# A change to a kernel

A Trainium2 kernel in raw Bass. Each change is traced through the code before it is run; then its result is given, and at the end why.

## The inputs

From the reference program:

~~~python
kernel_name = 'mk_gnn_preln_d2_gnn_r8_3218f6'
~~~

The reference program's inputs, by name, type and shape:

~~~text
x: float32 [2500, 512]
src: int32 [40000]
dst: int32 [40000]
L0_gnn_weight: float32 [512, 512]
L0_gnn_bias: float32 [512]
L1_gnn_Wq: float32 [2, 512, 512]
L1_gnn_bq: float32 [2, 512]
L1_gnn_Wk: float32 [2, 512, 512]
L1_gnn_Wv: float32 [2, 512, 512]
L1_gnn_Wo: float32 [2, 512, 512]
L1_gnn_bo: float32 [2, 512]
L1_gnn_W1: float32 [2, 256, 512]
L1_gnn_b1: float32 [2, 256]
L1_gnn_W2: float32 [2, 512, 256]
L1_gnn_b2: float32 [2, 512]
L1_gnn_g1: float32 [2, 512]
L1_gnn_beta1: float32 [2, 512]
L1_gnn_g2: float32 [2, 512]
L1_gnn_beta2: float32 [2, 512]
L1_gnn_ln_g: float32 [512]
L1_gnn_ln_b: float32 [512]
~~~

## The kernel

This version passes the check below. Parts that the changes do not touch are left out, as marked.

~~~python
from contextlib import ExitStack
import concourse.bass as bass
from concourse import mybir
F32 = mybir.dt.float32
F16 = mybir.dt.float16
BF16 = mybir.dt.bfloat16
I32 = mybir.dt.int32
U32 = mybir.dt.uint32
U16 = mybir.dt.uint16
ALU = mybir.AluOpType
ACT = mybir.ActivationFunctionType
AXX = mybir.AxisListType.X
N = 2500
E = 40000
D = 512
H = 8
DH = D // H
# ... lines 18 to 20 left out
SCALING = float(DH) ** -0.5
P = 125
NT = N // P
FC = D // 128
HC = FF // 128
BANK = 512
EP = 125
NCOL = E // EP
GC = 2
NG = NCOL // GC
GE = GC * EP
# ... lines 32 to 48 stand in the diff
NCH = N // CH
KC = 500
SB = 3
TB = 3
HEAD0 = 6
NKC = N // KC
BPC = KC // P
UNITS = NT * H
LAG = 3
PROBS = 3
BY_DMA = (0, 2, 4)
BY_PE = tuple(k for k in range(NKC) if k not in BY_DMA)
HIGH_BY = {0: "POOL", 2: "POOL", 4: "ACT"}
LOW_BY = {0: "POOL", 2: "POOL", 4: "POOL"}
PB = 2
STAGES = 3
ACROSS = 4
# ... lines 66 to 74 left out
def apart(engine, waits_met):
    engine.sem_inc(waits_met, 1)
CUTS = ((0, 112), (112, 125))
BOTH = 16 * len(CUTS)
def load_rows(engine, tile, rows, landed):
    for p0, p1 in CUTS:
        engine.dma_start(tile[p0:p1], rows[p0:p1]).then_inc(landed, 16)
# ... lines 82 to 85 left out
    def __init__(self, engine, semaphore, base=0):
        self.engine, self.semaphore, self.base, self.n = engine, semaphore, base, 0
    def done(self, instruction):
        instruction.then_inc(self.semaphore, 1)
        self.n += 1
    def wait(self, but=0):
        self.engine.wait_ge(self.semaphore, self.base + self.n - but)
def gnn_kernel(nc, x, src_cols, dst_cols, src_runs, dst_runs, w0, bias0, wq, wk, wv, wo, w1, w2,
               vectors, lng, lnb, out):
    top = ExitStack()
    def sem(name):
        return top.enter_context(nc.semaphore(name))
    def dram(name, shape, dt):
        return nc.dram_tensor(name, shape, dt, kind="Internal").ap()
    def psum(ctx, name, shape, dt=F32):
        return ctx.enter_context(nc.psum_tensor(name, shape, dt))
    def sb(ctx, name, shape, dt=F32):
        return ctx.enter_context(nc.sbuf_tensor(name, shape, dt))
    counts = dram("counts", [TABLE, 1], U16)
# ... lines 105 to 112 left out
    with top:
        identity = sb(top, "identity", [128, 128])
        eps_col = sb(top, "eps_col", [128, 1])
        consts_ready = sem("consts_ready")
        dve_steps = sem("dve_steps")
        waits_met = sem("waits_met")
        xt = sb(top, "xt", [128, FC, N])
        vec = sb(top, "vec", [128, 30])
        keys = sb(top, "keys", [128, H, N], F16)
        values = sb(top, "values", [P, H, NT, 2 * DH], F16)
        first_heads, last_heads, straight = sem("first_heads"), sem("last_heads"), sem("straight")
        front(nc, sem, psum, sb, locals())
        transformer(nc, sem, psum, sb, locals())
def front(nc, sem, psum, sb, g):
    x, w0, bias0, xt = g["x"], g["w0"], g["bias0"], g["xt"]
    src_cols, dst_cols, src_runs, dst_runs = g["src_cols"], g["dst_cols"], g["src_runs"], g["dst_runs"]
    counts, bias_rows, x1_rows = g["counts"], g["bias_rows"], g["x1_rows"]
    pair_flat, deg_flat = g["pair_flat"], g["deg_flat"]
    identity, eps_col, consts_ready = g["identity"], g["eps_col"], g["consts_ready"]
    vec, q_tiles, k_heads, v_heads = g["vec"], g["q_tiles"], g["k_heads"], g["v_heads"]
    keys, values = g["keys"], g["values"]
    first_heads, last_heads, straight = g["first_heads"], g["last_heads"], g["straight"]
    XR = 4
    STAGED = NT - 1
    APART = 17
    dve_steps, waits_met = g["dve_steps"], g["waits_met"]
# ... lines 139 to 149 stand in the diff
        hw_rooms = (keys[0:P, H // 2:H, :].rearrange("p h n -> p (h n)")[:, 0:2 * 9 * D].bitcast(F32),
                    values[:, H // 2:H, :, :].rearrange("p h t e -> p (h t e)").bitcast(F32))
        hw_tiles = [room.rearrange("p (t d) -> p t d", d=D)[:, t, :] for room, n in zip(hw_rooms, (9, 10)) for t in range(n)]
        hw_tiles.append(sb(ctx, "hw_last", [P, D])[:, :])
        def hw(t):
            return hw_tiles[t]
        norm = sb(ctx, "norm", [P, NT])
        cell = sb(ctx, "cell", [EP, NCOL], U32)
        count = sb(ctx, "count", [EP, NCOL], U16)
        needed_i = sb(ctx, "needed_i", [1, NT], I32)
# ... lines 160 to 166 stand in the diff
        x1_rstd = sb(ctx, "x1_rstd", [P, 1])
# ... lines 168 to 201 stand in the diff
            deg_root = sb(first, "deg_root", [P, NT])
            stats = sb(first, "stats", [P, NT, 6])
            mv = sb(first, "mv", [P, NT, 2])
            root = sb(first, "root", [P, NT])
            rstd = sb(first, "rstd", [P, NT])
            shift = sb(first, "shift", [P, NT])
        with ExitStack() as second:
            bias = [sb(second, f"edge_bias{b}", [P, N]) for b in range(2)]
            xr = [sb(second, f"x_ring{r}", [P, D]) for r in range(XR)]
            weights = dict(wq=g["wq"], wk=g["wk"], wv=g["wv"])
            projection_weights(sb, second, weights)
            bq8 = sb(second, "bq8", [128, FC])
            qf = sb(second, "qf", [128, FC, P])
            q_both = [sb(second, f"q_both{b}", [128, FC, 2, P], F16) for b in range(2)]
            k_hi = [sb(second, f"k_hi{b}", [128, FC, P], F16) for b in range(2)]
            k_lo = [sb(second, f"k_lo{b}", [128, FC, P], F16) for b in range(2)]
# ... lines 218 to 224 stand in the diff
        turn_ps = [psum(ctx, f"turn_ps{b}", [128, BANK]) for b in range(2)]
        agg_ps = [psum(ctx, f"agg_ps{b}", [128, BANK]) for b in range(2)]
        x1_ps = psum(ctx, "x1_ps", [128, BANK])
        edges_loaded = sem("edges_loaded")
# ... lines 229 to 235 stand in the diff
        zeroed = sem("zeroed")
        ramps_ready = sem("ramps_ready")
        rows_loaded = [sem("rows_loaded0"), sem("rows_loaded1")]
# ... lines 239 to 241 left out
        cells_ready = sem("cells_ready")
        onehots_ready = sem("onehots_ready")
        onehots_used = sem("onehots_used")
        deg_ready = sem("deg_ready")
        deg_stored = sem("deg_stored")
        deg_loaded = sem("deg_loaded")
        needed_ready = sem("needed_ready")
        needed_turned = sem("needed_turned")
        variances_ready = sem("variances_ready")
        roots_ready = sem("roots_ready")
        scales_ready = sem("scales_ready")
        norm_ready = sem("norm_ready")
        h_ready = sem("h_ready")
        h_turned = sem("h_turned")
        ht_ready = sem("ht_ready")
        hw_summed = sem("hw_summed")
        hw_ready = sem("hw_ready")
        first_done = sem("first_done")
# ... lines 260 to 272 left out
        weights_loaded = sem("weights0_loaded")
# ... lines 274 to 276 left out
        q_high, k_high, v_high = sem("q0_high"), sem("k0_high"), sem("v0_high")
        q_low, k_low, v_low = sem("q0_low"), sem("k0_low"), sem("v0_low")
        qkv_stored = [sem("qkv0_stored0"), sem("qkv0_stored1")]
        QKV = 6 * 16 + BOTH
        x1_var = sem("x1_var")
        x1_rooted = sem("x1_rooted")
        x1_scaled = sem("x1_scaled")
# ... lines 284 to 289 stand in the diff
                load_rows(sp, dst_run_i[:, :], dst_runs, runs_loaded)
                load_rows(sp, src_run_i[:, :], src_runs, runs_loaded)
                load_rows(sp, dst_i[:, :], dst_cols, edges_loaded)
                load_rows(sp, src_i[:, :], src_cols, edges_loaded)
# ... lines 294 to 308 stand in the diff
                    sp.wait_ge(bias_ready, NKC * (t + 1))
                    store_rows(sp, bias_rows[t * P:(t + 1) * P, :], bias[t % 2][:, :], bias_stored[t % 2])
                def store_x1(t):
                    sp.wait_ge(x1_ready, t + 1)
                    store_rows(sp, x1_rows[:, t * D:(t + 1) * D], xr[t % XR][:, :], x1_stored[t % XR])
                def store_q(t):
                    b = t % 2
                    sp.wait_ge(q_low, t + 1)
                    for odd in range(2):
                        sp.dma_start(q_tiles[t * DH:(t + 1) * DH, :].rearrange("d (c o x) -> d o c x", o=2, c=FC)[:, odd, :, :],
                                     q_both[b][64 * odd:64 * odd + 64, :, :, :].rearrange("p c s n -> p c (s n)")
                                     ).then_inc(qkv_stored[b], 16)
                def store_k(t):
                    b = t % 2
                    sp.wait_ge(k_low, t + 1)
                    for part, tile in ((0, k_hi[b]), (1, k_lo[b])):
                        for odd in range(2):
                            rows_of = k_heads[:, t * P:(t + 1) * P].rearrange("(c o s d) n -> o s d c n", c=FC, o=2, s=2)
                            sp.dma_start(rows_of[odd, part, :, :, :], tile[64 * odd:64 * odd + 64, :, :]).then_inc(qkv_stored[b], 16)
                def store_v(t):
                    sp.wait_ge(v_low, t + 1)
                    store_rows(sp, v_heads[:, t * 2 * DH:(t + 1) * 2 * DH].rearrange("(h p) e -> p h e", h=H), v_both[t % 2][:, :, :],
                               qkv_stored[t % 2])
                def keys_back(heads, landed):
                    for h in heads:
                        sp.dma_start(keys[:, h, 0:STAGED * P], k_heads[h * 128:(h + 1) * 128, 0:STAGED * P]).then_inc(landed, 16)
# ... lines 335 to 347 left out
                def load_parts(t):
                    last_group = sp.value_load(needed_i[0:1, t:t + 1], min_val=1, max_val=NG)
# ... lines 350 to 352 left out
                    for side in range(SIDES):
                        at = slice(side * N, (side + 1) * N)
                        load_rows(sp, parts[t % 2][:, at], counts_rows[t * P:(t + 1) * P, at], parts_loaded[t % 2])
# ... lines 356 to 365 stand in the diff
                    if t >= 3:
                        store_q(t - 3)
                        store_k(t - 3)
                    store_x1(t - 2)
                    if t >= 3:
                        store_v(t - 3)
# ... lines 372 to 378 left out
                for t in range(APART, NT):
# ... lines 380 to 385 left out
                    store_q(t - 2)
                    store_k(t - 2)
                    store_v(t - 2)
                    store_bias(t - 1)
                    store_x1(t - 1)
                    load_parts(t)
                store_q(NT - 2)
                store_k(NT - 2)
                store_v(NT - 2)
                for b in range(2):
                    sp.wait_ge(qkv_stored[b], QKV * len(range(b, STAGED, 2)))
                keys_back(range(2), first_heads)
# ... lines 398 to 409 left out
                for b in range(2):
                    sp.wait_ge(bias_stored[b], BOTH * NT // 2)
                sp.wait_ge(qkv_stored[(NT - 1) % 2], QKV * (STAGED // 2) + 32)
                for r in range(XR):
                    sp.wait_ge(x1_stored[r], BOTH * NT // XR)
                sp.wait_ge(straight, 4 * 16 + BOTH)
            @block.gpsimd
            def _(pool):
                pool.memset(identity[:, :], 0.0).then_inc(consts_ready, 1)
                pool.memset(eps_col[:, :], EPS).then_inc(consts_ready, 1)
                pool.wait_ge(consts_ready, 2)
                pool.affine_select(out=identity[:, :], in_=identity[:, :], compare_op=ALU.not_equal, fill=1.0,
# ... lines 422 to 441 stand in the diff
                    for c in range(q * GC, (q + 1) * GC):
                        pool.indirect_dma_start(counts, bass.IndirectOffsetOnAxis(cell[:, c:c + 1], 0),
                                                count[:, c:c + 1], None, compute_op=ALU.add).then_inc(group_writes[n], 16)
                for n in range(SIDES):
                    pool.wait_ge(group_writes[n], 16 * GC * NG // SIDES)
                    pool.sem_inc(groups_landed, 1)
            @block.vector
            def _(dve):
# ... lines 450 to 455 stand in the diff
                        own = slice((c // GC) * GE, (c // GC + 1) * GE)
                        after = GE - EP - (c % GC) * EP
# ... lines 458 to 475 stand in the diff
                                         ALU.mult, ALU.add).then_inc(pairs_ready, 1)
                dve.wait_ge(edges_loaded, 2 * BOTH)
# ... lines 478 to 544 stand in the diff
                    steps.wait()
                    steps.done(dve.scalar_tensor_tensor(xr[r][:, :], conv[:, :], 0.0, xr[r][:, :], ALU.max, ALU.add))
                    steps.wait()
                    dve.sem_inc(x1_ready, 1)
                    steps.done(dve.bn_stats(x1_stats[:, :], xr[r][:, :]))
                    steps.wait()
# ... lines 551 to 555 left out
                    steps.wait()
                    dve.scalar_tensor_tensor(x1_shift[:, :], x1_mv[:, 0:1], -1.0, x1_rstd[:, :], ALU.mult, ALU.mult
                                             ).then_inc(x1_scaled, 1)
                def low_q(t):
                    b = t % 2
                    dve.wait_ge(q_high, t + 1)
                    dve.tensor_tensor(q_both[b][:, :, 1, :], qf[:, :, :], q_both[b][:, :, 0, :], ALU.subtract).then_inc(q_low, 1)
# ... lines 563 to 567 left out
                def low_v(t):
                    b = t % 2
                    dve.wait_ge(v_high, t + 1)
                    dve.tensor_tensor(v_both[b][:, :, DH:2 * DH], v_ps[:, :].rearrange("p (h d) -> p h d", h=H),
                                      v_both[b][:, :, 0:DH], ALU.subtract).then_inc(v_low, 1)
                def piece(k):
                    return slice(k * KC, (k + 1) * KC)
                def merge(t):
                    b = t % 2
                    dve.wait_ge(parts_loaded[b], SIDES * BOTH * (t // 2 + 1))
                    if t >= 2:
                        dve.wait_ge(bias_ready, NKC * (t - 1))
                    for k in range(NKC):
                        dve.tensor_tensor(cnt[b][:, piece(k)], parts[b][:, piece(k)], parts[b][:, N + k * KC:N + (k + 1) * KC],
                                          ALU.add).then_inc(merged, 1)
                def least(t):
                    b = t % 2
                    dve.wait_ge(merged, NKC * (t + 1))
                    if t >= 2:
                        dve.wait_ge(bias_stored[b], BOTH * (t // 2))
                    for k in range(NKC):
                        dve.tensor_scalar(bias[b][:, piece(k)], cnt[b][:, piece(k)], 1.0, None, ALU.max).then_inc(least_ready, 1)
                def mask(t):
                    b = t % 2
                    dve.wait_ge(log_ready, 2 * (t + 1))
                    for k in range(NKC):
# ... lines 594 to 599 stand in the diff
                    least(t)
                    if t >= 1:
                        low_q(t - 1)
# ... lines 603 to 615 left out
                    low_q(t)
                    low_k(t)
                    low_v(t)
# ... lines 619 to 632 stand in the diff
                act.dma_start(deg_col[:, :], deg_flat[0:N, :].rearrange("(t p) o -> p (t o)", p=P),
# ... lines 634 to 653 stand in the diff
                    if u >= 2:
                        act.wait_ge(cnt_t_used, u - 1)
                    act.copy(turned_sb[u % 2][0:P, :], turn_ps[u % 2][0:P, 0:KC]).then_inc(cnt_t_ready, 1)
                def logarithm(t):
                    act.wait_ge(least_ready, NKC * (t + 1))
                    act.activation(bias[t % 2][:, :], bias[t % 2][:, :], ACT.Ln).then_inc(log_ready, 1)
                def absent(t):
                    act.wait_ge(cnt_turned, NKC * (t + 1))
                    act.wait_ge(least_ready, NKC * (t + 1))
                    act.activation(cnt[t % 2][:, :], cnt[t % 2][:, :], ACT.Relu, bias=1.0, scale=-1.0).then_inc(log_ready, 1)
                def normalise(t):
                    act.wait_ge(x1_var, t + 1)
                    act.activation(x1_root[:, :], x1_mv[:, 1:2], ACT.Sqrt, bias=eps_col[0:P, :]).then_inc(x1_rooted, 1)
                    act.wait_ge(x1_scaled, t + 1)
                    act.activation(h[t % 2][:, :], xr[t % XR][:, :], ACT.Relu,
                                   bias=x1_shift[:, :], scale=x1_rstd[:, :]).then_inc(x1_h, 1)
                def keep_turned(t):
                    if t == 0:
                        act.wait_ge(zeroed, 16 * ZDMAS)
                    act.wait_ge(x1_turned, t + 1)
                    act.copy(xt[:, :, t * P:(t + 1) * P],
                             x1_ps[:, 0:FC * P].rearrange("p (c n) -> p c n", c=FC)).then_inc(xt_ready, 1)
                def high_q(t):
# ... lines 677 to 680 left out
                    for o in range(FC):
                        act.activation(qf[:, o, :], q_ps[:, o * P:(o + 1) * P], ACT.Identity,
                                       bias=bq8[:, o:o + 1], scale=SCALING).then_inc(q_scaled, 1)
# ... lines 684 to 730 left out
            def _(pe):
                for q in range(QP):
                    pe.wait_ge(onehots_ready, 2 * (q + 1))
                    for c in range(QC):
                        mm = pe.matmul(deg_ps[:, :], lhsT=onehot_hi[q % 2][:, c, :], rhs=onehot_lo[q % 2][:, c, :],
# ... lines 736 to 761 stand in the diff
                    pe.wait_ge(merged, u + 1)
                    if u >= 2:
                        pe.wait_ge(cnt_t_ready, u - 1)
                    for j in range(BPC):
                        at = (k * BPC + j) * P
                        mm = pe.transpose(turn_ps[u % 2][0:P, j * P:(j + 1) * P], cnt[t % 2][:, at:at + P], identity[0:P, 0:P])
                    mm.then_inc(cnt_turned, 1)
                def add(t, k):
# ... lines 770 to 773 left out
                    for j in range(BPC):
                        s = k * BPC + j
                        mm = pe.matmul(agg_ps[t % 2][0:P, :], lhsT=turned_sb[u % 2][0:P, j * P:(j + 1) * P],
                                       rhs=hw(s), start=(s == 0), stop=(s == NT - 1))
                    mm.then_inc(cnt_t_used, 1)
                def turn_x1(t):
                    pe.wait_ge(x1_h, t + 1)
                    for c in range(FC):
                        mm = pe.transpose(x1_ps[:, c * P:(c + 1) * P], h[t % 2][:, c * 128:(c + 1) * 128], identity[0:P, 0:P])
                    mm.then_inc(x1_turned, 1)
                def project(t, name, ps, summed, read, count):
# ... lines 785 to 789 left out
                    for o in range(FC):
                        for k in range(FC):
                            mm = pe.matmul(ps[:, o * P:(o + 1) * P], lhsT=weights[name][:, k, o * 128:(o + 1) * 128],
# ... lines 793 to 841 left out
        weights = ctx.enter_context(ExitStack())
# ... lines 843 to 861 left out
def load_weights(engine, g, layer, qkv_weights):
    for name in ("wq", "wk", "wv"):
        engine.dma_start(g[name + "_sb"][:, :, :].rearrange("p c d -> p (c d)"), g[name][layer * 128:(layer + 1) * 128, :]
                         ).then_inc(qkv_weights, 16)
def projections(nc, sem, psum, sb, g, layer):
    xt, keys, values, vec, q_tiles = g["xt"], g["keys"], g["values"], g["vec"], g["q_tiles"]
    wq_sb, wk_sb, wv_sb = g["wq_sb"], g["wk_sb"], g["wv_sb"]
    gain, shift = g["last_gain"], g["last_shift"]
    VB = 2
# ... lines 871 to 989 left out
    xt, keys, values, vec, q_tiles = g["xt"], g["keys"], g["values"], g["vec"], g["q_tiles"]
    bias_rows, identity, stats = g["bias_rows"], g["identity"], g["stats"]
# ... lines 992 to 996 left out
        bias = [sb(ctx, f"mask{b}", [P, N]) for b in range(2)]
# ... lines 998 to 1356 left out
    xt, vec, eps_col, stats = g["xt"], g["vec"], g["eps_col"], g["stats"]
    AHEAD = 2
# ... lines 1359 to 1361 left out
        mv = sb(ctx, "bn_mv", [128, FC, 2])
        root = sb(ctx, "bn_root", [128, FC])
# ... lines 1364 to 1499 left out
def final_norm(nc, sem, psum, sb, g):
    xt, x1, lng_sb, identity, eps_col, out = g["xt"], g["x1_back"], g["lng_sb"], g["identity"], g["eps_col"], g["out"]
    gain, shift = g["last_gain"], g["last_shift"]
    GROUP, BANKS, ROWS = 4, 8, 6
    with ExitStack() as ctx:
        rows = [sb(ctx, f"ln_rows{r}", [P, D]) for r in range(ROWS)]
        stats = sb(ctx, "ln_stats", [P, NT, 6])
        mv = sb(ctx, "ln_mv", [P, NT, 2])
        root = sb(ctx, "ln_root", [P, NT])
        rstd = sb(ctx, "ln_rstd", [P, NT])
        turn_ps = [psum(ctx, f"ln_turn{r}", [P, BANK]) for r in range(BANKS)]
# ... lines 1511 to 1594 left out
    def columns(v):
        layers, f = v.shape
        return v.reshape(layers, f // 128, 128).transpose(0, 2, 1).reshape(layers * 128, f // 128)
# ... lines 1598 to 1620 left out
~~~

## The check

Each version is built for the chip and then run in the instruction-level simulator with its race detector on. The run must end, and the outputs must be finite and agree with the reference within bounds. A version can fail by a data race, a semaphore race, a deadlock, NaN or inf, wrong values, a read of memory that it has not written, or a refusal by the build. The simulator fills memory that was never written with NaN and refuses most reads of bytes that still belong to an earlier tile. The race detector takes semaphore waits and drains, with what follows from them, as order. Queue order serves between TensorE's matmuls and transposes, except in the row-tile case below; on another engine it does not order a compute instruction's write after an earlier compute instruction's read, whatever the distance. It also counts as data races, when nothing orders them, two engines on one PSUM bank and 32-partition quadrant, reads included; two matmuls from different row tiles of one tiling mode into one bank and quadrant; and two Pool instructions in which different Q7 cores both read or both write the same 16 partitions, the cores being counted from each operand's start partition. A wait on an engine's compute instruction covers its earlier compute instructions. Most reads of SBUF or PSUM bytes last written under another tensor's name are refused, padding included.

## Change 1, to the kernel above

~~~diff
--- before.py
+++ after.py
@@ -32,17 +32,17 @@
 PER_ROW = 4
 NB = NG // PER_ROW
 BC = PER_ROW * GC
-LATER = 4096.0
-EARLY = 2
-AHEAD = 5
+LATER = 1024.0
 SIDES = 2
 ROW = SIDES * N
-SAVED = 4
+SPARE = SIDES * GE
 ZCOLS = 12216
 ZREP = 2
 ZDMAS = 8
-TABLE = 128 * ZCOLS * ZDMAS
-assert TABLE >= N * ROW + SIDES * GE
+ZCELLS = 128 * ZCOLS
+TABLE = ZCELLS * ZDMAS
+assert TABLE >= SPARE + N * ROW
+GATED = 6
 MASKED = -1.0e30
 FLOOR = -1.0e20
 CH = 250
@@ -139,11 +139,15 @@
     HI, LO = 40, 64
     QP = 8
     QC = NCOL // QP
-    HALVES = 2
-    TH = NT // HALVES
-    counts_rows = counts[0:N * ROW, :].rearrange("(n m) o -> n (m o)", m=ROW)
-    counts_flat = counts.rearrange("(p a) o -> p (a o)", p=128)
-    zeros = xt[:, :, :].rearrange("p c n -> p (c n)")[:, 0:ZCOLS // ZREP // 2]
+    LC = -(-NCOL // 128)
+    NEEDED = LC * 128
+    XPARTS = 2
+    XT = NT // XPARTS
+    LEAST_AT, NEEDED_AT = 4, 9
+    counts_rows = counts[SPARE:SPARE + N * ROW, :].rearrange("(n m) o -> n (m o)", m=ROW)
+    xt_flat = xt[:, :, :].rearrange("p c n -> p (c n)")
+    zeros = xt_flat[:, 0:ZCOLS // ZREP // 2]
+    w0_sb = xt_flat[:, ZCOLS // ZREP // 2:ZCOLS // ZREP // 2 + FC * D].rearrange("p (c d) -> p c d", c=FC)
     with ExitStack() as ctx:
         parts = [keys[0:P, 2 * b:2 * b + 2, :].rearrange("p h n -> p (h n)").bitcast(U16)[:, 0:ROW] for b in range(2)]
         cnt = [values[:, 2 * b:2 * b + 2, :, :].rearrange("p h t e -> p (h t e)").bitcast(F32)[:, 0:N] for b in range(2)]
@@ -160,7 +164,7 @@
         h = [sb(ctx, f"h{b}", [P, D]) for b in range(2)]
         turned_sb = [sb(ctx, f"turned{b}", [128, KC]) for b in range(2)]
         bias0_sb = sb(ctx, "bias0_sb", [P, D])
-        conv = sb(ctx, "conv", [P, D])
+        zeros_due_i = sb(ctx, "zeros_due_i", [1, GATED], I32)
         x1_stats = sb(ctx, "x1_stats", [P, 6])
         x1_mv = sb(ctx, "x1_mv", [P, 2])
         x1_root = sb(ctx, "x1_root", [P, 1])
@@ -168,34 +172,41 @@
         x1_shift = sb(ctx, "x1_shift", [P, 1])
         with ExitStack() as first:
             x_sb = sb(first, "x_sb", [P, NT, D])
-            room = keys[:, 0:H // 2, :].rearrange("p h n -> p (h n)")
-            w0_sb = room[:, 0:2 * FC * D].bitcast(F32).rearrange("p (c d) -> p c d", c=FC)
-            room = room[0:EP, 2 * FC * D:].bitcast(BF16)
+            room = keys[0:EP, 0:H // 2, :].rearrange("p h n -> p (h n)").bitcast(BF16)
             onehot_lo = [room[:, b * QC * LO:(b + 1) * QC * LO].rearrange("p (c w) -> p c w", w=LO) for b in range(2)]
             room = values[:, 0:H // 2, :, :].rearrange("p h t e -> p (h t e)").bitcast(BF16)
             onehot_hi = [room[:, b * QC * HI:(b + 1) * QC * HI].rearrange("p (c w) -> p c w", w=HI) for b in range(2)]
-            below = room[:, 2 * QC * HI:2 * QC * HI + TH * NCOL].rearrange("p (t c) -> p t c", t=TH)
-            earlier = sb(first, "earlier", [EP, 2 * GE - EP])
             src_i = sb(first, "src_i", [EP, NCOL], I32)
             dst_i = sb(first, "dst_i", [EP, NCOL], I32)
             digit_i = sb(first, "digit_i", [EP, 2, NCOL], I32)
             digit = sb(first, "digit", [EP, 2, NCOL], BF16)
             ramp_i = sb(first, "ramp_i", [EP, LO], I32)
             ramp = sb(first, "ramp", [EP, LO], BF16)
-            pair = sb(first, "pair", [EP, NCOL])
             spare_i = sb(first, "spare_i", [EP, NCOL], I32)
             side_i = sb(first, "side_i", [EP, NCOL], I32)
-            home = sb(first, "home", [EP, NCOL])
-            to_spare = sb(first, "to_spare", [EP, NCOL])
             group_i = sb(first, "group_i", [EP, NCOL], I32)
             src_run_i = sb(first, "src_run_i", [EP, NCOL], I32)
             dst_run_i = sb(first, "dst_run_i", [EP, NCOL], I32)
             pair_run = sb(first, "pair_run", [EP, NCOL])
+            block_i = sb(first, "block_i", [1, ZDMAS], I32)
+            block_start = sb(first, "block_start", [1, ZDMAS])
+            step16 = sb(first, "step16", [1, ZDMAS])
+            most = sb(first, "most", [1, 1])
+            reached_blocks = sb(first, "reached_blocks", [1, ZDMAS])
+            zeros_due = sb(first, "zeros_due", [1, GATED])
+            pair = sb(first, "pair", [EP, NCOL])
+            home = sb(first, "home", [EP, NCOL])
+            to_spare = sb(first, "to_spare", [EP, NCOL])
+            earlier = sb(first, "earlier", [EP, 2 * GE - EP], BF16)
             pair_row = [sb(first, f"pair_row{b}", [EP, PER_ROW * GE]) for b in range(2)]
             matches = [sb(first, f"matches{r}", [EP, GE], BF16) for r in range(2)]
-            tally = sb(first, "tally", [EP, NCOL])
+            tally = [sb(first, f"tally{b}", [EP, BC]) for b in range(2)]
             moved = sb(first, "moved", [EP, BC])
-            needed = sb(first, "needed", [EP, NT])
+            dst_f = sb(first, "dst_f", [EP, NCOL])
+            least_col = sb(first, "least_col", [128, LC])
+            tile_end_i = sb(first, "tile_end_i", [NT, 1], I32)
+            tile_end = sb(first, "tile_end", [NT, 1])
+            below = sb(first, "below", [NT, NCOL])
             needed_col = sb(first, "needed_col", [NT, 1])
             deg_sb = sb(first, "deg_sb", [HI, LO])
             deg_col = sb(first, "deg_col", [P, NT])
@@ -218,7 +229,8 @@
             v_both = [sb(second, f"v_both{b}", [P, H, 2 * DH], F16) for b in range(2)]
         with ExitStack() as first:
             deg_ps = psum(first, "deg_ps", [HI, LO])
-            needed_ps = psum(first, "needed_ps", [NT, 2 * 128])
+            needed_ps = psum(first, "needed_ps", [128, BANK])
+            least_ps = psum(first, "least_ps", [NT, BANK])
         q_ps = psum(ctx, "q_ps", [128, BANK])
         k_ps = psum(ctx, "k_ps", [128, BANK])
         v_ps = psum(ctx, "v_ps", [P, BANK])
@@ -229,7 +241,7 @@
         runs_loaded = sem("runs_loaded")
         pairs_ready = sem("pairs_ready")
         pairs_stored = sem("pairs_stored")
-        x_loaded = sem("x_loaded")
+        x_loaded = [sem(f"x_loaded{q}") for q in range(XPARTS)]
         w0_loaded = sem("w0_loaded")
         bias0_loaded = sem("bias0_loaded")
         zeros_ready = sem("zeros_ready")
@@ -284,6 +296,9 @@
         x1_h = sem("x1_h")
         x1_turned = sem("x1_turned")
         xt_ready = sem("xt_ready")
+        zero_rows = zeros.bitcast(U16).unsqueeze(1).broadcast_to([128, ZREP, ZCOLS // ZREP])
+        def zero_block(k):
+            return counts[k * ZCELLS:(k + 1) * ZCELLS, :].rearrange("(p r c) o -> p r (c o)", p=128, r=ZREP)
         with nc.Block() as block:
             @block.sync
             def _(sp):
@@ -294,15 +309,20 @@
                 sp.wait_ge(pairs_ready, 1)
                 store_rows(sp, pair_flat.rearrange("o (p c) -> (o p) c", p=EP), pair_run[:, :], pairs_stored)
                 sp.wait_ge(pairs_stored, BOTH)
-                for k in range(NB):
+                def load_pairs(k):
                     if k >= 2:
                         sp.wait_ge(rows_used, k - 1)
                     at = slice(k * PER_ROW * GE, (k + 1) * PER_ROW * GE)
                     load_rows(sp, pair_row[k % 2][:, :], pair_flat[:, at].broadcast_to([EP, PER_ROW * GE]), rows_loaded[k % 2])
+                load_pairs(0)
+                for k in range(1, ZDMAS):
+                    load_pairs(k)
+                    sp.wait_ge(zeroed, 16 * k)
+                    sp.dma_start(zero_block(k), zero_rows).then_inc(zeroed, 16)
                 sp.dma_start(bias0_sb[:, :], bias0.broadcast_to([P, D])).then_inc(bias0_loaded, 16)
                 sp.dma_start(vec[:, :], g["vectors"][0:128, :]).then_inc(vec_loaded, 16)
-                sp.wait_ge(needed_ready, 3)
-                sp.wait_ge(first_done, 1)
+                for k in range(ZDMAS, NB):
+                    load_pairs(k)
                 def load_x(t):
                     load_rows(sp, xr[t % XR][:, :], x[t * P:(t + 1) * P, :], x_back[t % XR])
                 def store_bias(t):
@@ -356,10 +376,14 @@
                 def room_for_x(t):
                     sp.wait_ge(x1_stored[t % XR], BOTH * (t // XR))
                     sp.wait_ge(x1_h, t - XR + 1)
+                sp.wait_ge(onehots_used, QP)
+                sp.wait_ge(needed_ready, 4)
+                sp.wait_ge(zeroed, 16 * ZDMAS)
                 load_parts(0)
-                load_weights(sp, weights, 0, weights_loaded)
+                sp.wait_ge(first_done, 1)
                 for t in range(XR - 1):
                     load_x(t)
+                load_weights(sp, weights, 0, weights_loaded)
                 load_parts(1)
                 for t in range(2, APART):
                     store_bias(t - 2)
@@ -422,20 +446,29 @@
                                    base=0, pattern=[[-1, 128]], channel_multiplier=1).then_inc(consts_ready, 1)
                 pool.iota(spare_i[:, :], pattern=[[0, NG // SIDES], [GE, SIDES], [EP, GC]], base=0,
                           channel_multiplier=1).then_inc(ramps_ready, 1)
-                pool.memset(earlier[:, :], 1.0 + LATER).then_inc(ramps_ready, 1)
+                pool.memset(earlier[:, :], LATER).then_inc(ramps_ready, 1)
                 pool.wait_ge(ramps_ready, 2)
                 pool.affine_select(out=earlier[:, :], in_=earlier[:, :], compare_op=ALU.is_gt, fill=1.0,
                                    base=GE - EP, pattern=[[-1, 2 * GE - EP]], channel_multiplier=1
                                    ).then_inc(ramps_ready, 1)
                 pool.iota(ramp_i[:, :], pattern=[[1, LO]], base=0, channel_multiplier=0).then_inc(ramps_ready, 1)
-                pool.iota(side_i[:, :], pattern=[[0, NG // SIDES], [N, SIDES], [0, GC]], base=0,
+                pool.iota(side_i[:, :], pattern=[[0, NG // SIDES], [N, SIDES], [0, GC]], base=SPARE,
                           channel_multiplier=0).then_inc(ramps_ready, 1)
+                pool.iota(block_i[:, :], pattern=[[1, ZDMAS]], base=0, channel_multiplier=0).then_inc(ramps_ready, 1)
+                pool.memset(step16[:, :], 16.0).then_inc(ramps_ready, 1)
+                pool.iota(tile_end_i[:, :], pattern=[[0, 1]], base=P, channel_multiplier=P).then_inc(ramps_ready, 1)
                 pool.iota(group_i[:, :], pattern=[[1, NG], [0, GC]], base=1, channel_multiplier=0).then_inc(ramps_ready, 1)
-                pool.wait_ge(zeroed, 16 * ZDMAS)
                 for q in range(NG):
                     n, turn = q % SIDES, q // SIDES
                     if q % PER_ROW == 0:
-                        pool.wait_ge(cells_ready, q // PER_ROW + 1)
+                        k = q // PER_ROW
+                        pool.wait_ge(cells_ready, k + 1)
+                        if k < GATED:
+                            blocks = pool.value_load(zeros_due_i[0:1, k:k + 1], min_val=16, max_val=16 * ZDMAS)
+                            pool.wait_ge(zeroed, blocks)
+                            apart(pool, waits_met)
+                        elif k == GATED:
+                            pool.wait_ge(zeroed, 16 * ZDMAS)
                     if turn > 0:
                         pool.wait_ge(group_writes[n], 16 * GC * turn)
                         pool.sem_inc(groups_landed, 1)
@@ -450,6 +483,9 @@
                 steps = Steps(dve, dve_steps)
                 def tallies(k):
                     dve.wait_ge(rows_loaded[k % 2], BOTH * (k // 2 + 1))
+                    here = tally[k % 2]
+                    if k < GATED:
+                        steps.done(dve.tensor_reduce(most[:, :], pair_row[k % 2][0:1, :], AXX, ALU.max))
                     for c in range(BC):
                         if c >= 2:
                             steps.wait(but=1)
@@ -458,18 +494,50 @@
                         at = k * BC + c
                         steps.done(dve.scalar_tensor_tensor(
                             matches[c % 2][:, :], pair_row[k % 2][:, own], pair[:, at:at + 1],
-                            earlier[:, after:after + GE], ALU.is_equal, ALU.mult, accum_out=tally[:, at:at + 1]))
+                            earlier[:, after:after + GE], ALU.is_equal, ALU.mult, accum_out=here[:, c:c + 1]))
                     steps.wait()
                     dve.sem_inc(rows_used, 1)
                     at = slice(k * BC, (k + 1) * BC)
-                    steps.done(dve.scalar_tensor_tensor(moved[:, :], tally[:, at], LATER - 0.5, to_spare[:, at],
+                    steps.done(dve.scalar_tensor_tensor(moved[:, :], here[:, :], LATER - 0.5, to_spare[:, at],
                                                         ALU.is_gt, ALU.mult))
-                    steps.done(dve.scalar_tensor_tensor(count[:, at], tally[:, at], LATER - 0.5, tally[:, at],
+                    steps.done(dve.scalar_tensor_tensor(count[:, at], here[:, :], LATER - 0.5, here[:, :],
                                                         ALU.is_lt, ALU.mult))
-                    steps.wait(but=1)
+                    if k < GATED:
+                        steps.done(dve.scalar_tensor_tensor(
+                            reached_blocks[:, :], block_start[:, :], most[:, :], step16[:, :],
+                            ALU.is_le, ALU.mult, accum_out=zeros_due[:, k:k + 1]))
+                        steps.wait()
+                        steps.done(dve.tensor_copy(zeros_due_i[:, k:k + 1], zeros_due[:, k:k + 1]))
+                    else:
+                        steps.wait(but=1)
                     steps.done(dve.tensor_tensor(cell[:, at], moved[:, :], home[:, at], ALU.add))
                     steps.wait()
                     dve.sem_inc(cells_ready, 1)
+                def onehots(q):
+                    if q >= 2:
+                        dve.wait_ge(onehots_used, q - 1)
+                    for d, (hot, width) in enumerate(((onehot_hi, HI), (onehot_lo, LO))):
+                        dve.tensor_tensor(hot[q % 2][:, :, :],
+                                          digit[:, d, q * QC:(q + 1) * QC].unsqueeze(2).broadcast_to([EP, QC, width]),
+                                          ramp[:, 0:width].unsqueeze(1).broadcast_to([EP, QC, width]),
+                                          ALU.is_equal).then_inc(onehots_ready, 1)
+                def least_nodes():
+                    dve.wait_ge(needed_turned, 1)
+                    full = NCOL // 128
+                    steps.done(dve.tensor_reduce(least_col[:, 0:full], needed_ps[:, 0:full * 128].rearrange(
+                        "p (j e) -> p j e", e=128)[:, :, 0:EP], AXX, ALU.min))
+                    steps.done(dve.tensor_reduce(least_col[0:NCOL % 128, full:full + 1],
+                                                 needed_ps[0:NCOL % 128, full * 128:full * 128 + EP], AXX, ALU.min))
+                    steps.wait()
+                    dve.sem_inc(needed_ready, 1)
+                def last_groups():
+                    dve.wait_ge(needed_turned, 2)
+                    steps.done(dve.scalar_tensor_tensor(below[:, :], least_ps[:, 0:NCOL], tile_end[:, :],
+                                                        group_i[0:NT, :], ALU.is_lt, ALU.mult))
+                    steps.wait()
+                    steps.done(dve.tensor_reduce(needed_col[:, :], below[:, :], AXX, ALU.max))
+                    steps.wait()
+                    dve.sem_inc(needed_ready, 1)
                 dve.memset(zeros, 0.0).then_inc(zeros_ready, 1)
                 dve.wait_ge(runs_loaded, 2 * BOTH)
                 dve.scalar_tensor_tensor(pair_run[:, :], dst_run_i[:, :], float(N), src_run_i[:, :],
@@ -478,67 +546,64 @@
                 steps.done(dve.scalar_tensor_tensor(pair[:, :], dst_i[:, :], float(N), src_i[:, :], ALU.mult, ALU.add))
                 steps.done(dve.tensor_scalar(digit_i[:, 0, :], dst_i[:, :], 6, None, ALU.logical_shift_right))
                 steps.done(dve.tensor_scalar(digit_i[:, 1, :], dst_i[:, :], LO - 1, None, ALU.bitwise_and))
-                dve.wait_ge(ramps_ready, 6)
+                dve.wait_ge(ramps_ready, 9)
                 steps.wait()
                 steps.done(dve.scalar_tensor_tensor(home[:, :], dst_i[:, :], float(N), pair[:, :], ALU.mult, ALU.add))
                 steps.done(dve.tensor_copy(ramp[:, :], ramp_i[:, :]))
+                steps.done(dve.tensor_scalar(block_start[:, :], block_i[:, :], ZCELLS / 2, -(SPARE + N) / 2, ALU.mult, ALU.add))
                 steps.wait()
                 steps.done(dve.tensor_tensor(home[:, :], home[:, :], side_i[:, :], ALU.add))
                 steps.wait()
                 steps.done(dve.tensor_copy(digit[:, :, :], digit_i[:, :, :]))
-                steps.done(dve.scalar_tensor_tensor(to_spare[:, :], spare_i[:, :], float(N * ROW), home[:, :], ALU.add, ALU.subtract))
+                steps.done(dve.tensor_copy(dst_f[:, :], dst_i[:, :]))
+                steps.done(dve.tensor_copy(tile_end[:, :], tile_end_i[:, :]))
+                steps.done(dve.scalar_tensor_tensor(to_spare[:, :], spare_i[:, :], 0.0, home[:, :], ALU.add, ALU.subtract))
                 steps.wait()
-                for q in range(QP):
-                    if q >= 2:
-                        dve.wait_ge(onehots_used, q - 1)
-                    for d, (hot, width) in enumerate(((onehot_hi, HI), (onehot_lo, LO))):
-                        dve.tensor_tensor(hot[q % 2][:, :, :],
-                                          digit[:, d, q * QC:(q + 1) * QC].unsqueeze(2).broadcast_to([EP, QC, width]),
-                                          ramp[:, 0:width].unsqueeze(1).broadcast_to([EP, QC, width]),
-                                          ALU.is_equal).then_inc(onehots_ready, 1)
-                for k in range(EARLY):
-                    tallies(k)
-                for half in range(HALVES):
-                    for t in range(TH):
-                        steps.done(dve.scalar_tensor_tensor(below[:, t, :], dst_i[:, :], float(P * (half * TH + t + 1)),
-                                                            group_i[:, :], ALU.is_lt, ALU.mult))
-                    steps.wait()
-                    steps.done(dve.tensor_reduce(needed[:, half * TH:(half + 1) * TH], below[:, :, :], AXX, ALU.max))
-                    steps.wait()
                 dve.sem_inc(needed_ready, 1)
-                for k in range(EARLY, AHEAD):
-                    tallies(k)
-                dve.wait_ge(x_loaded, BOTH)
+                onehots(0)
+                onehots(1)
+                tallies(0)
+                for q in range(2, 5):
+                    onehots(q)
+                tallies(1)
+                for q in range(5, QP):
+                    onehots(q)
+                tallies(2)
+                dve.wait_ge(onehots_used, QP)
+                dve.tensor_scalar(deg_sb[:, :], deg_ps[:, :], 1.0, None, ALU.max).then_inc(deg_ready, 1)
                 for t in range(NT):
+                    if t % XT == 0:
+                        dve.wait_ge(x_loaded[t // XT], BOTH)
                     steps.done(dve.bn_stats(stats[:, t, :], x_sb[:, t, :]))
                 steps.wait()
                 for t in range(NT):
                     ins = dve.bn_aggr(mv[:, t, :], stats[:, t, :])
                 ins.then_inc(variances_ready, 1)
-                dve.wait_ge(needed_turned, 1)
-                steps.done(dve.tensor_reduce(needed_col[:, :], needed_ps[:, 0:EP], AXX, ALU.max))
-                steps.wait()
-                dve.sem_inc(needed_ready, 1)
-                dve.wait_ge(needed_turned, 2)
-                dve.tensor_scalar(needed_i[:, :], needed_ps[0:1, 128:128 + NT], 1.0, None, ALU.max
-                                  ).then_inc(needed_ready, 1)
-                dve.wait_ge(roots_ready, 1)
+                tallies(3)
+                dve.wait_ge(roots_ready, 2)
                 steps.done(dve.reciprocal(rstd[:, :], root[:, :]))
                 steps.wait()
                 dve.scalar_tensor_tensor(shift[:, :], mv[:, :, 0], -1.0, rstd[:, :], ALU.mult, ALU.mult).then_inc(scales_ready, 1)
-                dve.wait_ge(onehots_used, QP)
-                dve.tensor_scalar(deg_sb[:, :], deg_ps[:, :], 1.0, None, ALU.max).then_inc(deg_ready, 1)
-                dve.wait_ge(roots_ready, 2)
                 dve.reciprocal(norm[:, :], deg_root[:, :]).then_inc(norm_ready, 1)
-                for k in range(AHEAD, NB):
+                tallies(4)
+                tallies(5)
+                least_nodes()
+                for k in range(6, 10):
                     tallies(k)
-                dve.wait_ge(hw_ready, NT)
-                dve.wait_ge(zeroed, 16 * ZDMAS)
-                dve.sem_inc(first_done, 1)
-                dve.wait_ge(bias0_loaded, 16)
+                last_groups()
+                for k in range(10, 14):
+                    tallies(k)
+                dve.wait_ge(needed_turned, 3)
+                dve.tensor_scalar(needed_i[:, :], needed_ps[0:1, NEEDED:NEEDED + NT], 1.0, None, ALU.max
+                                  ).then_inc(needed_ready, 1)
+                for k in range(14, NB):
+                    tallies(k)
                 def convolve(t):
                     r = t % XR
                     dve.wait_ge(cnt_t_used, NKC * (t + 1))
+                    if t >= 2:
+                        dve.wait_ge(x1_turned, t - 1)
+                    conv = h[t % 2]
                     steps.done(dve.scalar_tensor_tensor(conv[:, :], agg_ps[t % 2][0:P, :], norm[:, t:t + 1], bias0_sb[:, :],
                                                         ALU.mult, ALU.add))
                     dve.wait_ge(x_back[r], BOTH * (t // XR + 1))
@@ -594,6 +659,9 @@
                         dve.scalar_tensor_tensor(bias[b][:, piece(k)], cnt[b][:, piece(k)], MASKED, bias[b][:, piece(k)],
                                                  ALU.mult, ALU.add).then_inc(bias_ready, 1)
                 merge(0)
+                dve.wait_ge(hw_ready, NT)
+                dve.sem_inc(first_done, 1)
+                dve.wait_ge(bias0_loaded, 16)
                 for t in range(APART):
                     if t >= 2:
                         low_v(t - 2)
@@ -619,14 +687,12 @@
             @block.scalar
             def _(act):
                 act.wait_ge(zeros_ready, 1)
-                for k in range(ZDMAS):
-                    act.dma_start(counts_flat[:, k * ZCOLS:(k + 1) * ZCOLS].rearrange("p (r c) -> p r c", r=ZREP),
-                                  zeros.bitcast(U16).unsqueeze(1).broadcast_to([128, ZREP, ZCOLS // ZREP])).then_inc(zeroed, 16)
-                load_rows(act, x_sb[:, :, :], x.rearrange("(t p) d -> p t d", p=P), x_loaded)
-                act.dma_start(w0_sb[:, :, :], w0.rearrange("(c p) d -> p c d", p=128)).then_inc(w0_loaded, 16)
-                act.wait_ge(consts_ready, 3)
-                act.wait_ge(variances_ready, 1)
-                act.activation(root[:, :], mv[:, :, 1], ACT.Sqrt, bias=eps_col[0:P, :]).then_inc(roots_ready, 1)
+                act.dma_start(zero_block(0), zero_rows).then_inc(zeroed, 16)
+                x_tiles = x.rearrange("(t p) d -> p t d", p=P)
+                for q in range(XPARTS):
+                    tiles = slice(q * XT, (q + 1) * XT)
+                    load_rows(act, x_sb[:, tiles, :], x_tiles[:, tiles, :], x_loaded[q])
+                act.dma_start(w0_sb, w0.rearrange("(c p) d -> p c d", p=128)).then_inc(w0_loaded, 16)
                 act.wait_ge(deg_ready, 1)
                 act.dma_start(deg_flat.rearrange("(a b) o -> a (b o)", b=LO), deg_sb[:, :]).then_inc(deg_stored, 16)
                 act.wait_ge(deg_stored, 16)
@@ -634,20 +700,33 @@
                               allow_slow_non_contiguous=True).then_inc(deg_loaded, 16)
                 act.wait_ge(deg_loaded, 16)
                 act.activation(deg_root[:, :], deg_col[:, :], ACT.Sqrt).then_inc(roots_ready, 1)
+                act.wait_ge(consts_ready, 3)
+                act.wait_ge(variances_ready, 1)
+                act.activation(root[:, :], mv[:, :, 1], ACT.Sqrt, bias=eps_col[0:P, :]).then_inc(roots_ready, 1)
                 act.wait_ge(scales_ready, 1)
-                act.wait_ge(norm_ready, 1)
-                for t in range(NT):
-                    b = t % 2
+                def nodes_h(t):
                     if t >= 2:
                         act.wait_ge(h_turned, t - 1)
-                    act.activation(h[b][:, :], x_sb[:, t, :], ACT.Relu,
+                    act.activation(h[t % 2][:, :], x_sb[:, t, :], ACT.Relu,
                                    bias=shift[:, t:t + 1], scale=rstd[:, t:t + 1]).then_inc(h_ready, 1)
+                def turned_h(t):
                     act.wait_ge(h_turned, t + 1)
                     if t >= 2:
                         act.wait_ge(hw_summed, t - 1)
-                    act.copy(turned_sb[b][:, :], turn_ps[b][:, 0:FC * P]).then_inc(ht_ready, 1)
+                    act.copy(turned_sb[t % 2][:, :], turn_ps[t % 2][:, 0:FC * P]).then_inc(ht_ready, 1)
+                def scaled_hw(t):
                     act.wait_ge(hw_summed, t + 1)
-                    act.activation(hw(t), agg_ps[b][0:P, :], ACT.Copy, scale=norm[:, t:t + 1]).then_inc(hw_ready, 1)
+                    act.activation(hw(t), agg_ps[t % 2][0:P, :], ACT.Copy, scale=norm[:, t:t + 1]).then_inc(hw_ready, 1)
+                nodes_h(0)
+                nodes_h(1)
+                turned_h(0)
+                act.wait_ge(norm_ready, 1)
+                for t in range(NT):
+                    if t + 1 < NT:
+                        turned_h(t + 1)
+                    if t + 2 < NT:
+                        nodes_h(t + 2)
+                    scaled_hw(t)
                 def chunk(t, k):
                     u = NKC * t + k
                     act.wait_ge(cnt_turned, u + 1)
@@ -736,26 +815,46 @@
                                        start=(q == 0 and c == 0), stop=(q == QP - 1 and c == QC - 1))
                     mm.then_inc(onehots_used, 1)
                 pe.wait_ge(consts_ready, 3)
-                pe.wait_ge(needed_ready, 1)
-                pe.transpose(needed_ps[:, 0:EP], needed[:, :], identity[0:EP, 0:EP]).then_inc(needed_turned, 1)
-                pe.wait_ge(needed_ready, 2)
-                pe.transpose(needed_ps[0:1, 128:128 + NT], needed_col[:, :], identity[0:NT, 0:NT]).then_inc(needed_turned, 1)
-                pe.wait_ge(w0_loaded, 16)
-                for t in range(NT):
-                    b = t % 2
+                def turn_h(t):
                     pe.wait_ge(h_ready, t + 1)
                     if t >= 2:
                         pe.wait_ge(ht_ready, t - 1)
                     for c in range(FC):
-                        mm = pe.transpose(turn_ps[b][:, c * P:(c + 1) * P], h[b][:, c * 128:(c + 1) * 128], identity[0:P, 0:P])
+                        mm = pe.transpose(turn_ps[t % 2][:, c * P:(c + 1) * P], h[t % 2][:, c * 128:(c + 1) * 128],
+                                          identity[0:P, 0:P])
                     mm.then_inc(h_turned, 1)
+                def times_w0(t):
                     pe.wait_ge(ht_ready, t + 1)
                     if t >= 2:
                         pe.wait_ge(hw_ready, t - 1)
                     for c in range(FC):
-                        mm = pe.matmul(agg_ps[b][0:P, :], lhsT=turned_sb[b][:, c * P:(c + 1) * P], rhs=w0_sb[:, c, :],
+                        mm = pe.matmul(agg_ps[t % 2][0:P, :], lhsT=turned_sb[t % 2][:, c * P:(c + 1) * P], rhs=w0_sb[:, c, :],
                                        start=(c == 0), stop=(c == FC - 1))
                     mm.then_inc(hw_summed, 1)
+                def columns(j):
+                    return slice(j * 128, min((j + 1) * 128, NCOL))
+                pe.wait_ge(needed_ready, 1)
+                for j in range(LC):
+                    mm = pe.transpose(needed_ps[0:min(128, NCOL - j * 128), j * 128:j * 128 + EP], dst_f[:, columns(j)],
+                                      identity[0:EP, 0:EP])
+                mm.then_inc(needed_turned, 1)
+                turn_h(0)
+                pe.wait_ge(w0_loaded, 16)
+                for t in range(NT):
+                    if t + 1 < NT:
+                        turn_h(t + 1)
+                    times_w0(t)
+                    if t == LEAST_AT:
+                        pe.wait_ge(needed_ready, 2)
+                        for j in range(LC):
+                            rows = min(128, NCOL - j * 128)
+                            mm = pe.matmul(least_ps[:, columns(j)], lhsT=least_col[0:rows, j:j + 1].broadcast_to([rows, NT]),
+                                           rhs=identity[0:rows, 0:rows], start=True, stop=True)
+                        mm.then_inc(needed_turned, 1)
+                    if t == NEEDED_AT:
+                        pe.wait_ge(needed_ready, 3)
+                        pe.transpose(needed_ps[0:1, NEEDED:NEEDED + NT], needed_col[:, :], identity[0:NT, 0:NT]
+                                     ).then_inc(needed_turned, 1)
                 pe.wait_ge(hw_ready, NT)
                 def turn(t, k):
                     u = NKC * t + k
~~~

### Trace

1. Hunks in order.
- Constants: `LATER` 1024, `SPARE = 500`, `ZCELLS`, `GATED = 6`; the spare cells move to the front of `counts`.
- `front` views: `counts_rows` shifts by 500 cells; `w0_sb` moves from `keys` into `xt`; `onehot_lo` starts at the base of `keys`.
- Tiles: `conv` is gone; `zeros_due_i`, `block_i`, `block_start`, `step16`, `most`, `reached_blocks`, `zeros_due`, `dst_f`, `least_col`, `tile_end` are new; `below` becomes a tile of its own; `earlier` becomes bf16; `tally` is double-buffered.
- PSUM: `needed_ps` widens, `least_ps` is new. `x_loaded` is split in two.
- SP: zeroing is chained between pair loads; `load_parts(0)` precedes `first_done`.
- Pool: three new ramps; `zeroed` is waited for by a loaded value.
- DVE: one-hots, tallies and statistics interleave; the needed group comes through PE; `convolve` uses `h[t % 2]`; `merge(0)` moves earlier.
- ACT and PE: the first layer is software-pipelined.

2. Table geometry. NCOL = 320, NG = 160, NB = 40, BC = 8, LC = 3. ZCELLS = 128·12216 = 1563648 and TABLE = 12509184, against 500 + 12500000. All values stay below 2^24, so fp32 is exact. `zeros` is 3054 floats, 6108 u16, which equals ZCOLS/2. `w0_sb` takes floats 3054 to 5102 of 10000 in `xt`. Both fit.

3. Does the gate under-count blocks? A cell is 500 + 5000·dst + src + 2500·side, at most 2·pair + 3000. `block_start` is b·781824 − 1500, compared by `ALU.is_le` with the row maximum, so every b with b·ZCELLS ≤ 2·most + 3000 counts 16. Block 0 always counts, and it holds the spare cells. The bound is conservative, including for unsorted edges.

4. Can `zeroed` be met early? ACT issues block 0; SP issues block k only after `sp.wait_ge(zeroed, 16 * k)`. Only one zeroing DMA is in flight, so 16·m means that blocks 0 to m−1 landed. The Trainium skill warns that two DMAs sharing a semaphore can fill each other's count; the chain prevents that. From k = 6 Pool waits for all 128. Scatters run beside zeroing of other blocks only, so addresses are disjoint. The zeros source is ordered for SP through ACT's `zeros_ready`.

5. Tallies, k = 0. `most` is the first step, then eight matches; at c = 2 `steps.wait(but=1)` covers match 0 and `most`. The full wait precedes the reads of `here`. `reached_blocks` and `zeros_due` are followed by `steps.wait()` before the copy to `zeros_due_i`; `cell` reads `moved` after that wait. A final wait precedes `cells_ready`, so Pool's load is ordered. At k = 2 `tally[0]` is rewritten after all its readers were waited on. For k ≥ 6 `but=1` covers `moved`. With LATER = 1024, counts reach at most 250 and a match with an earlier edge of the group gives at least 1024; 1 and 1024 are exact in bf16.

6. Ramps. Increments are spare 1, memset 2, select 3, ramp 4, side 5, block 6, step16 7, tile_end 8, group 9. The wait for 9 matches. `tile_end` is 125·(p+1).

7. Needed groups. `dst_f` is waited on before `needed_ready` 1. PE transposes give [128,125], [128,125], [64,125] at columns 0, 128, 256. The reductions skip the gaps and write `least_col[:, 0:2]` and `[0:64, 2]`; the matmuls read just those rows with K = 128, 128, 64, M = 20, all from partition 0. `least_ps[:, 0:320]` is fully written. `below` has a single PSUM input. `NEEDED` = 384, 20 columns, lies inside 512. `needed_ready` goes 1, 2, 3, 4 and `needed_turned` 1, 2, 3, each answered in turn, and SP waits for 4.

8. Does PE's transposing into `needed_ps` meet DVE's read of `deg_ps`? DVE waits only for `onehots_used` 8, while PE goes straight on to the transposes, so the two are unordered. `deg_ps` is only 256 bytes wide. If allocations are packed, they share a bank and this is a conflict; if each takes its own bank, there is none. Three plus the five later full banks fit eight. No printed line decides it, so it remains a risk, not a finding.

9. Alignment: `earlier` is 375·2 = 750 bytes, followed by the fp32 `pair_row`. The Trainium skill requires operands to start at a multiple of the element size. With padded allocation this is met; the Trainium skill does not say how raw allocation pads. A second residual risk.

10. Pipelining. ACT at trip t: `turned_h(t+1)` waits `h_turned` t+2 and `hw_summed` t; `nodes_h(t+2)` waits `h_turned` t+1; `scaled_hw(t)` waits `hw_summed` t+1. PE: `turn_h(t+1)` needs `h_ready` t+2 and `ht_ready` t; `times_w0(t)` needs `ht_ready` t+1 and `hw_ready` t−1. At t = 0, h 0 and 1 exist and ht 0 follows; at t = 9 and t = 19 the same relation holds and the guards stop at NT. Each two-slot buffer has its reader waited on.

11. Cycle of waits? PE at t = 4 waits for `least_nodes`, which follows `tallies(5)`; DVE has given `norm_ready` before `tallies(4)`. At t = 9 PE waits for `last_groups`, which needs only PE's t = 4. SP's pair loads need `rows_used`, and DVE never waits for Pool in the tallies. `merge(0)` waits on `load_parts(0)`, which SP issues before waiting for `first_done`. No cycle shows.

12. Aliases. `parts[0]` overlays `onehot_lo`; SP waits `onehots_used` QP. `cnt[0]` overlays `onehot_hi`; DVE has the same wait. `load_x` follows `first_done`, after `hw_ready` NT, which covers ACT and PE reads of the first-phase tiles. `xt` is overwritten only after `x1_turned`, behind all w0 matmuls.

13. `conv = h[t % 2]`: at t = 0, 1 `cnt_t_used` puts it behind PE's reads of h. At t = 2 `x1_turned` 1 covers `turn_x1(0)`. ACT's write to the same slot waits `x1_scaled`, after DVE's waited read. PE's later loop order is left out; nothing printed makes `turn_x1(t-2)` depend on `convolve(t)`.

14. Statistics: each `x_loaded` half gets BOTH; `roots_ready` 2 covers both roots. Space: ctx loses about 2 KiB and the first phase gains under 1 KiB.

15. Weighing: no certain fault. The riskiest new access is the scatter beside unfinished zeroing, closed by `pool.wait_ge(zeroed, blocks)` on a conservative count with `sp.wait_ge(zeroed, 16 * k)`. The bank placement of `deg_ps` and the padding after `earlier` keep some doubt. The forecast is a pass.

Verdict before the run: it passes the check (chance of passing: 77 in 100).

### Result

The version passed the check. It also gave the right result on a Trainium2 chip.

## Why change 1 passed

A near version failed with a data race:

~~~text
RaceCondition: Single-core race (core 0)
WRITE(q_both0) without proper synchronization with prior op READ(zeros_due_i) which is Pool_sequencer instruction #143, but this WRITE is only synchronized with Pool_sequencer instructions through #128.
Prior Instruction I-1190 :  PL TensorLoad wait:S[cells_ready]>=6 out=[R[Pool_tmp_load_zeros_due_i_1189]] in=[dt.int32@zeros_due_i_set+5:[[6, 1], [1, 1]]] 
Current Instruction I-3453 : DVE TensorTensor wait:S[q0_high]>=1 out=[dt.float16@q_both0_set+125:[[1000, 128], [250, 4], [1, 125]]] in=[dt.float32@qf_set:[[500, 128], [1, 500]], dt.float16@q_both0_set:[[1000, 128], [250, 4], [1, 125]]] op=AluOpType.subtract  update:S[q0_low]++1
~~~

From that version to this one:

~~~diff
--- before.py
+++ after.py
@@ -165,4 +165,5 @@
         turned_sb = [sb(ctx, f"turned{b}", [128, KC]) for b in range(2)]
         bias0_sb = sb(ctx, "bias0_sb", [P, D])
+        zeros_due_i = sb(ctx, "zeros_due_i", [1, GATED], I32)
         x1_stats = sb(ctx, "x1_stats", [P, 6])
         x1_mv = sb(ctx, "x1_mv", [P, 2])
@@ -194,5 +195,4 @@
             reached_blocks = sb(first, "reached_blocks", [1, ZDMAS])
             zeros_due = sb(first, "zeros_due", [1, GATED])
-            zeros_due_i = sb(first, "zeros_due_i", [1, GATED], I32)
             pair = sb(first, "pair", [EP, NCOL])
             home = sb(first, "home", [EP, NCOL])
@@ -414,7 +414,4 @@
                     store_x1(t - 1)
                     load_parts(t)
-                store_q(NT - 2)
-                store_k(NT - 2)
-                store_v(NT - 2)
                 store_q(NT - 2)
                 store_k(NT - 2)
~~~

The easiest break was the lifetime of `zeros_due_i`. Pool reads it with `blocks = pool.value_load(zeros_due_i[0:1, k:k + 1], ...)` for k = 0 to 5, on its own queue and possibly late, behind scatters. The write side is ordered by `cells_ready`; nothing printed makes DVE's later work wait for the sixth load.

In the near version the tile stood in `first`, whose space the `second` tiles take again. The message names the pair: the TensorLoad with `wait:S[cells_ready]>=6`, at `zeros_due_i_set+5`, which is k = 5, and DVE's write of `q_both0`, the subtraction in `low_q`. DVE was synchronised with Pool's sequencer only through #128, while the load is #143. Here `zeros_due_i = sb(ctx, "zeros_due_i", [1, GATED], I32)` gives the tile bytes of its own beside `second`, so no `second` tile overwrites it. The other hunk of that diff drops a repeated set of `store_q`, `store_k` and `store_v` calls for `NT - 2`, which the message does not name.

The deciding rule, from the message, is that a register load by the sequencer is a read that another engine's write reusing its bytes must follow by synchronisation. The gate itself holds: `is_le` counts every block up to 2·most + 3000, and SP's chained `sp.wait_ge(zeroed, 16 * k)` keeps one zeroing DMA in flight.

The trace in hindsight. The forecast was right. Steps 3 to 5 carried it: the conservative block count, the chained zeroing and the order of `zeros_due_i` before `cells_ready`. 

Step 12 left out the decisive reader: it covers "ACT and PE reads" of the first-phase tiles and never asks which tiles Pool still reads when `second` overwrites their bytes. Step 15 therefore named the scatter as the riskiest access instead of the load's lifetime. The pass settles steps 8 and 9 for this build: no bank conflict on `deg_ps` and no refusal after `earlier`. Step 13 rested on a PE order that is left out, and step 11 passed over the left-out waits inside `load_parts`.

To carry over. When a change adds a register load from a tile whose bytes a later phase reuses, list that load as a reader and find the wait that puts it before the first overwrite by another engine; without one, add such a wait or give the tile bytes that outlive the load.
